# A change to a kernel

A Trainium2 kernel in raw Bass. Each change is traced through the code before it is run; then its result is given, and at the end why.

## The inputs

From the reference program:

~~~python
kernel_name = 'mk_decoder_preln_d2_seqx_r8_9543f6'
~~~

The reference program's inputs, by name, type and shape:

~~~text
x: float32 [8, 128, 256]
ctx_2048: float32 [8, 128, 256]
itok_BxS_0_1023: int32 [8, 128]
L0_attn_w_query: float32 [256, 2048]
L0_attn_wkv_a: float32 [256, 128]
L0_attn_wkv_b: float32 [64, 3072]
L0_attn_kv_norm_w: float32 [64]
L0_attn_out_proj_w: float32 [2048, 256]
L0_xattn_W_kvc: float32 [256, 64]
L0_xattn_W_dq: float32 [256, 96]
L0_xattn_W_uq: float32 [96, 2048]
L0_xattn_W_qr: float32 [96, 1024]
L0_xattn_W_uk: float32 [64, 2048]
L0_xattn_W_kr: float32 [64, 64]
L0_xattn_W_uv: float32 [64, 2048]
L0_xattn_W_o: float32 [2048, 256]
L0_ffn_gate_w: float32 [32, 256]
L0_ffn_gate_b: float32 [32]
L0_ffn_w_gate: float32 [32, 256, 128]
L0_ffn_b_gate: float32 [32, 128]
L0_ffn_w_up: float32 [32, 256, 128]
L0_ffn_b_up: float32 [32, 128]
L0_ffn_w_down: float32 [32, 128, 256]
L0_ffn_b_down: float32 [32, 256]
L1_attn_norm_w: float32 [256]
L1_attn_in_proj_w: float32 [1024, 256]
L1_attn_conv_w: float32 [512, 1, 4]
L1_attn_conv_b: float32 [512]
L1_attn_x_proj_w: float32 [33, 512]
L1_attn_dt_w: float32 [512, 1]
L1_attn_dt_b: float32 [512]
L1_attn_A_log: float32 [512, 16]
L1_attn_D_param: float32 [512]
L1_attn_out_proj_w: float32 [256, 512]
L1_xattn_w: float32 [256]
L1_xattn_u: float32 [256]
L1_ffn_w1: float32 [1024, 256]
L1_ffn_w2: float32 [256, 1024]
~~~

## The kernel

This version passes the check below. Parts that the changes do not touch are left out, as marked.

~~~python
import concourse.bass as bass
from concourse import mybir
from contextlib import ExitStack
fp32 = mybir.dt.float32
bf16 = mybir.dt.bfloat16
i32 = mybir.dt.int32
u32 = mybir.dt.uint32
ALU = mybir.AluOpType
ACT = mybir.ActivationFunctionType
AX = mybir.AxisListType
P = 128
NB = 8
D = 256
DC = D // P
T = NB * P
# ... lines 16 to 19 left out
QC = 96
VH = 128
E = 32
TOPK = 4
I = 128
NBLK = 64
# ... lines 26 to 35 left out
class Chain:
    def __init__(self, eng, sem):
        self.eng, self.sem, self.base, self.n = eng, sem, 0, 0
    def mark(self, ins):
        ins.then_inc(self.sem, 1)
        self.n += 1
    def wait(self):
        self.eng.wait_ge(self.sem, self.base + self.n)
    def link(self, ins):
        self.mark(ins)
        self.wait()
    def enter(self, i, per):
        self.before, self.per = self.n, per
        self.base, self.n = self.n + i * per, 0
    def leave(self, rounds):
        assert self.n == self.per, (self.n, self.per)
        self.base, self.n = 0, self.before + rounds * self.per
def decoder(nc, a, out):
    ctx = ExitStack()
    with ctx:
        def sem(name):
            return nc.alloc_semaphore(name=name)
        WORDS = 53200
        arena = ctx.enter_context(nc.sbuf_tensor("arena", [P, WORDS], fp32))
        ps = ctx.enter_context(nc.psum_tensor("ps", [P, 8, 512], fp32))
# ... lines 61 to 63 left out
        def view(at, n, pat=None, dt=fp32, parts=P, **dims):
            assert at + n <= WORDS, (at, n)
            v = arena[0:parts, at:at + n]
            if dt is not fp32:
                v = v.bitcast(dt)
            return v.rearrange(pat, **dims) if pat else v
# ... lines 70 to 73 left out
        at = 6144
        ident = view(at, P); at += P
# ... lines 76 to 89 left out
        rstd, both = scales[:, 0], scales[:, 1]
# ... lines 91 to 96 left out
        A0 = W0 + 16384
# ... lines 98 to 101 left out
        for name, base, kc, cw in (("A", A0, P, DC), ("X", X0, QC, 1)):
            o = base
            L = {"kc": kc, "chunks": cw}
# ... lines 105 to 144 left out
        class Norm:
# ... lines 146 to 184 left out
            def pool_mean_square(self, eng, step, dst):
                eng.wait_ge(self.rstd_ready, 2 * len(self.parts))
                eng.tensor_tensor(dst, rstd, rstd, ALU.mult).then_inc(step, 1)
                eng.wait_ge(step, 1)
                eng.tensor_tensor(dst, dst, mv[:, :, 1], ALU.mult).then_inc(step, 1)
# ... lines 190 to 200 left out
            def act(self, eng, scale=None, pairs=(0, NB // 2), into=None):
                for k in range(*pairs):
                    eng.wait_ge(self.hT_done, k + 1)
                    src = ps[:, self.banks[k % 2], :].rearrange("p (b c t) -> p c b t", b=2, c=DC)
                    dst = hT[:, :, k * D:(k + 1) * D].rearrange("p c (b t) -> p c b t", b=2)
# ... lines 206 to 209 left out
                    elif scale is None:
                        eng.activation(dst, src, ACT.Copy).then_inc(self.hT_ready, 1)
# ... lines 212 to 241 left out
        def dve_keys(eng, ch, L, K, rms):
            for half in range(2):
# ... lines 244 to 267 left out
                ch.wait()
# ... lines 269 to 277 left out
        def act_key_tokens(eng, L, K):
            eng.wait_ge(K.tok_done, 1)
            eng.activation(L["kvn"], ps[:, 4, :].rearrange("p (b r) -> p b r", b=NB), ACT.Copy).then_inc(K.tok, 1)
        loads = {}
        def load(eng, name, dst, src):
            if name not in loads:
                loads[name] = [sem("ld_" + name), 0]
            loads[name][1] += 16
            eng.dma_start(dst, src).then_inc(loads[name][0], 16)
        def loaded(eng, *names):
            for n in names:
                eng.wait_ge(loads[n][0], loads[n][1])
# ... lines 290 to 298 left out
        LA, LX = layer["A"], layer["X"]
        with nc.Block() as block:
# ... lines 301 to 331 left out
            def _(eng):
                eng.memset(ident, 0.0).then_inc(s_const, 1)
# ... lines 334 to 348 left out
                eng.tensor_copy(ident_b, ident).then_inc(s_const, 1)
# ... lines 350 to 353 left out
            def _(eng):
                ch = Chain(eng, s_ch1)
                eng.wait_ge(kr_done, 1)
                src = ps[:, 0, 0:256].rearrange("p (c m) -> p c m", c=DC)
                for k, dst in enumerate((LX["wkv"][:, 0, :, R:P], LX["wkv"][:, 1, :, 0:R],
                                         LX["wkv"][:, 2, :, 0:R], LX["wkv"][:, 2, :, R:P])):
                    eng.tensor_copy(dst, src[:, :, R * (k // 2):R * (k // 2) + R]).then_inc(kr_ready, 1)
# ... lines 361 to 371 left out
                for b in range(NB):
                    eng.tensor_scalar(maskX[:, b, :], maskX[:, b, :], small[:, 16 + b:17 + b], None,
                                      ALU.subtract).then_inc(s_seg, 1)
# ... lines 375 to 383 left out
                for n in range(H):
                    L, p = (LX, n) if n < 8 else (LA, n - 8)
                    eng.wait_ge(vo_done, n + 1)
                    eng.tensor_copy(L["wvo"][R:P, p, :], ps[R:P, 2 + n % 2, D:2 * D]).then_inc(vo_odd, 1)
            @block.scalar
            def _(eng):
                act_key_tokens(eng, LX, keysX)
                for g in range(2):
                    eng.wait_ge(absX_done, g + 1)
                    for e in range(2):
                        dst = LX["wq"][0:QC, 0, 8 * g:8 * g + 8].rearrange("p (q e) m -> p q (e m)", e=2)
                        src = ps[0:QC, 2 + g, :].rearrange("p (q e r) -> p q e r", q=4, e=2)
# ... lines 396 to 398 left out
                for k in range(4):
# ... lines 400 to 403 left out
                    for e in range(2):
                        dst = LA["wq"][:, c, 8 * g:8 * g + 8].rearrange("p (q e) m -> p q (e m)", e=2)
                        src = ps[:, k % 2, :].rearrange("p (q e r) -> p q e r", q=4, e=2)
# ... lines 407 to 409 left out
                for n in range(H):
                    L, p = (LX, n) if n < 8 else (LA, n - 8)
                    eng.wait_ge(vo_done, n + 1)
                    eng.activation(L["wvo"][0:R, p, :], ps[0:R, 2 + n % 2, 0:D], ACT.Copy).then_inc(vo_even, 1)
# ... lines 414 to 467 left out
        def near(b, g, off):
            g += off
            return (b - 1, g + 4) if g < 0 else (b + 1, g - 4) if g > 3 else (b, g)
# ... lines 471 to 475 left out
        def pipeline(eng, rounds, stages, ahead, behind):
            for off, emit in ahead:
                emit(0, off)
            four(stages, 0, True, False)
            with eng.Fori(1, rounds - 1) as b:
                four(stages, b, False, False)
            four(stages, rounds - 1, False, True)
            for off, emit in behind:
                emit(rounds - 1, off)
        swap_pairs = [k ^ 1 for k in range(32)]
        def attention(tag, L, scale, mask, per_batch_mask, prefetch, norm, tail_pe, tail_act):
# ... lines 487 to 496 left out
            src = hT if chunks == DC else L["qc"].unsqueeze(1)
# ... lines 498 to 574 left out
            def dve_softmax(eng, b, g):
# ... lines 576 to 581 left out
                eng.tensor_tensor(sm[:, d], ps[:, psS + d, :].rearrange("p (h t) -> p h t", h=GH),
                                  m.unsqueeze(1).to_broadcast([P, GH, P]), ALU.add).then_inc(masked, 1)
                eng.wait_ge(masked, s + 1)
                eng.tensor_reduce(mx[:, d], sm[:, d], AX.X, ALU.max).then_inc(mx_ready, 1)
# ... lines 586 to 591 left out
            def dve_normalise(eng, b, g):
# ... lines 593 to 597 left out
                eng.tensor_tensor(un[:, d], ps[:, psU, 0:GH * R].rearrange("p (h r) -> p h r", h=GH),
                                  rinv[:, d].unsqueeze(2).to_broadcast([P, GH, R]), ALU.mult).then_inc(un_ready, 1)
            def dve_residual(eng, b):
                eng.wait_ge(o_done, 4 * b + 4)
                eng.tensor_tensor(x[:, bass.ds(b, 1), :].rearrange("p a f -> p (a f)"),
                                  x[:, bass.ds(b, 1), :].rearrange("p a f -> p (a f)"),
                                  ps[:, psO, 0:D], ALU.add).then_inc(res_ready, 1)
# ... lines 605 to 614 left out
            def act_probs(eng, b, g):
# ... lines 616 to 619 left out
                eng.activation(prT[:, d, :], ps[:, psT, :], ACT.Copy).then_inc(prT_ready, 1)
            def act_values(eng, b, g):
# ... lines 622 to 625 left out
                eng.activation(uT[:, d], ps[:, psV, 0:D].rearrange("p (a s) -> p a s", a=2),
                               ACT.Copy).then_inc(uT_ready, 1)
            with nc.Block() as block:
# ... lines 629 to 670 left out
                def _(eng):
                    RO = lambda b, g: pool_rotate(eng, b, g)
                    pipeline(eng, NB, [(3, RO)], [(0, RO), (1, RO), (2, RO)], [])
# ... lines 674 to 677 left out
        wgu = view(W0, 16384, "p (c e m) -> p c e m", c=DC, e=E)
        hd = nc.dram_tensor("tokens", (T, D), fp32).ap()
        ys = nc.dram_tensor("expert_out", (NBLK * P, D), fp32).ap()
        def prefetch_up(eng):
            for e in range(0, E, 8):
                for c in range(DC):
                    load(eng, "wgu", wgu[:, c, e:e + 8], a["E_gu"][:, c, e:e + 8])
# ... lines 685 to 691 left out
                               start=c == 0, stop=c == DC - 1)
            t.then_inc(qc_done, 1)
        def act_latents(eng, k):
            eng.wait_ge(qc_done, k + 1)
            eng.activation(LX["qc"][0:QC, k * 512:(k + 1) * 512], ps[0:QC, 2 + k, :], ACT.Copy).then_inc(qc_ready, 1)
# ... lines 697 to 707 stand in the diff
        lg_done = sem("logits_done")
        tokens_out = sem("tokens_out")
        def pe_logits(eng, k):
            for b in range(4 * k, 4 * k + 4):
                eng.wait_ge(normM.hT_ready, b // 2 + 1)
                dst = ps[:, 2 + k, (b % 4) * E:(b % 4 + 1) * E]
                for c in range(DC):
                    eng.matmul(dst, hT[:, c, b * P:(b + 1) * P], gate_w[:, c, :], start=c == 0, stop=False)
                t = eng.matmul(dst, ones[0:1, :], gate_b[0:1, :], start=False, stop=True)
            t.then_inc(lg_done, 1)
        attention("X", LX, float(VH + R) ** -0.5, maskX, True, prefetch_down, normM, pe_logits, lambda eng, k: None)
        o = X0
        top = view(o, 64, "p (b k) -> p b k", b=NB); o += 64
        topi = view(o, 64, "p (b k) -> p b k", dt=u32, b=NB); o += 64
        idxf = view(o, 32, "p (b k) -> p b k", b=NB); o += 32
        gw = view(o, 32, "p (b k) -> p b k", b=NB); o += 32
        gsum = view(o, NB); o += NB
        iotaE = view(o, E); o += E
        iotaJ = view(o, NBLK); o += NBLK
        pick = view(o, 1024, "p (n e) -> p n e", e=E); o += 1024
        prod = view(o, 1024, "p (n e) -> p n e", e=E); o += 1024
# ... lines 729 to 732 left out
        incl = view(o, E); o += E
        base = view(o, E); o += E
        place = view(o, 256, "p (b e) -> p b e", b=NB); o += 256
        slot = view(o, 32); o += 32
        slot_i = view(o, 32, dt=i32); o += 32
# ... lines 738 to 744 stand in the diff
        at_blk = view(o, 1024, "p (m j) -> p m j", dt=bf16, m=NB * TOPK); o += 1024
        id_blk = view(o, 2048, "p (e m j) -> p e m j", dt=bf16, e=2, m=NB * TOPK); o += 2048
        tok_lo = view(o, NBLK); o += NBLK
        blk = view(o, 32); o += 32
        assert o <= 51104
        tok_i = small[:, 0:NBLK + 1].bitcast(i32)
        iotaT, iotaP = small[:, 64:65], small[:, 128:256]
        tok_u = small[:, 68:72].bitcast(i32)
        s_iota, s_sel = sem("iota_ready"), sem("sel_ready")
        pos_done = sem("positions_done")
        s_route, w_exp = sem("route_step"), sem("gate_exp")
        memb_ready, owner_ready = sem("memb_ready"), sem("owner_ready")
# ... lines 757 to 771 stand in the diff
                eng.iota(iotaE, pattern=[[1, E]], base=0, channel_multiplier=0,
                         allow_small_or_imprecise_dtypes=True).then_inc(s_iota, 1)
                eng.iota(iotaJ, pattern=[[1, NBLK]], base=0, channel_multiplier=0,
                         allow_small_or_imprecise_dtypes=True).then_inc(s_iota, 1)
                eng.iota(iotaP, pattern=[[1, P]], base=0, channel_multiplier=0,
# ... lines 777 to 783 left out
                eng.memset(sel[0:3 * E], 0.0).then_inc(s_sel, 1)
                for m in range(3):
                    eng.wait_ge(s_sel, m + 2)
                    eng.affine_select(out=sel[0:3 * E], in_=sel[0:3 * E], compare_op=ALU.not_equal, fill=1.0,
# ... lines 788 to 790 left out
            def _(eng):
                ch = Chain(eng, s_route)
# ... lines 793 to 803 left out
                eng.tensor_tensor(gw, top[:, :, 0:TOPK], top[:, :, 0:1].to_broadcast([P, NB, TOPK]),
                                  ALU.subtract).then_inc(neg_top, 1)
                ch.wait()
# ... lines 807 to 836 left out
                ch.wait()
# ... lines 838 to 841 left out
                for k in range(4):
                    ns = slice(8 * k, 8 * k + 8)
                    eng.tensor_tensor(at_pos[:, ns], slot[:, ns].unsqueeze(2).to_broadcast([P, 8, P]),
                                      iotaP.unsqueeze(1).to_broadcast([P, 8, P]), ALU.is_equal).then_inc(map_in, 1)
                ch.link(eng.tensor_scalar(cmp, incl, iotaT, None, ALU.is_le))
                ch.link(eng.tensor_reduce(owner, cmp, AX.X, ALU.add))
                eng.tensor_scalar(owner, owner, E - 1.0, None, ALU.min).then_inc(owner_ready, 1)
                eng.wait_ge(w_exp, 1)
                ch.link(eng.tensor_reduce(gsum, gw, AX.X, ALU.add))
                ch.link(eng.reciprocal(gsum, gsum))
                eng.tensor_tensor(gw, gw, gsum.unsqueeze(2).to_broadcast([P, NB, TOPK]), ALU.mult).then_inc(gw_ready, 1)
                eng.wait_ge(map_done, 2)
                eng.tensor_copy(owner_i[0:1, :], ps[0:1, 7, 0:NBLK]).then_inc(map_ready, 1)
                ch.link(eng.tensor_copy(tok_lo, ps[:, 6, 0:NBLK]))
                eng.scalar_tensor_tensor(tok_i[:, 0:NBLK], ps[:, 6, NBLK:2 * NBLK], float(P), tok_lo, ALU.mult,
# ... lines 857 to 859 left out
            def _(eng):
                eng.wait_ge(neg_top, 1)
                eng.activation(gw, gw, ACT.Exp).then_inc(w_exp, 1)
            @block.tensor
            def _(eng):
# ... lines 865 to 868 left out
                for n in range(NB * TOPK):
                    if n % 8 == 0:
                        eng.wait_ge(map_in, 1 + NB + n // 8 + 1)
                    t = eng.matmul(ps[:, 6, 0:2 * NBLK], at_pos[:, n], id_blk[:, :, n],
                                   start=n == 0, stop=n == NB * TOPK - 1)
                t.then_inc(map_done, 1)
                eng.wait_ge(owner_ready, 1)
                eng.matmul(ps[0:1, 7, 0:NBLK], owner, ident[:, 0:NBLK], start=True, stop=True).then_inc(map_done, 1)
# ... lines 877 to 1026 stand in the diff
        w1q = view(o, 1024, "p (k m) -> p k m", dt=bf16, k=DC); o += 1024
        w2q = view(o, 1024, "p (k m) -> p k m", dt=bf16, k=IC); o += 1024
        wab, wcl, wsc = view(o, 2), view(o + 2, 2), view(o + 4, 2)
        wab_ready, wsum_done, s_wq = sem("wab_ready"), sem("wsum_done"), sem("ternary_step")
        HALVES = ((0, NB // 2), (NB // 2, NB))
# ... lines 1032 to 1039 left out
        def scales_in(eng, ch, k):
            some = slice(*HALVES[k])
# ... lines 1042 to 1046 left out
        def scales_root(eng, k):
            some = slice(*HALVES[k])
            eng.wait_ge(roots_in, k + 1)
            eng.activation(roots[:, :, some], roots[:, :, some], ACT.Sqrt).then_inc(roots_ready, 1)
        def scales_out(eng, ch, k):
            some = slice(*HALVES[k])
# ... lines 1053 to 1055 left out
            for b in range(*HALVES[k]):
                eng.tensor_scalar(h[:, b, :], x[:, b, :], mv[:, b, 0:1], both[:, b:b + 1], ALU.subtract,
# ... lines 1058 to 1064 left out
        with nc.Block() as block:
            @block.sync
            def _(eng):
                load(eng, "vecs", vecs[:, 0:98], a["M_vec"])
                load(eng, "w_in", w_in, a["M_in"])
                eng.wait_ge(gathered[3], 16 * TOPK)
                load(eng, "w1", w1, a["F_w1"])
                eng.wait_ge(gathered[4], 16 * TOPK)
                load(eng, "w2", w2, a["F_w2"])
            @block.scalar
            def _(eng):
                scales_root(eng, 0)
                loaded(eng, "vecs")
                normS.act(eng, nw, pairs=(0, 2))
                for k, w in enumerate((w1, w2)):
                    loaded(eng, f"w{k + 1}")
                    eng.activation(magnitude[:, k], w.rearrange("p k m -> p (k m)"), ACT.Abs,
# ... lines 1082 to 1087 stand in the diff
                for m in range(4):
                    project_half(eng, m, 0)
                eng.wait_ge(wab_ready, 2)
                eng.matmul(ps[:, 3, 0:2], ones, wab, start=True, stop=True).then_inc(wsum_done, 1)
            @block.gpsimd
            def _(eng):
                for n in range(NB * TOPK):
                    eng.indirect_dma_start(yg[:, n, :], None, ys,
                                           bass.IndirectOffsetOnAxis(ap=slot_i[:, n:n + 1].bitcast(u32), axis=0)
                                           ).then_inc(gathered[n // TOPK], 16)
            @block.vector
            def _(eng):
# ... lines 1100 to 1105 stand in the diff
                        ch.link(eng.scalar_tensor_tensor(x[:, b], yg[:, b * TOPK + k], gw[:, b, k:k + 1], x[:, b],
                                                         ALU.mult, ALU.add))
                    normS.dve_stats(eng, b)
                    if b == HALVES[0][1] - 1:
                        normS.dve_variance(eng, 0)
# ... lines 1111 to 1114 left out
                cw_.link(eng.tensor_scalar(wcl, ps[:, 3, 0:2], 1.0 / (D * INNER), 1e-5, ALU.mult, ALU.max))
# ... lines 1116 to 1129 left out
        assert o <= 45440
# ... lines 1131 to 1156 left out
        with nc.Block() as block:
# ... lines 1158 to 1165 left out
            def _(eng):
# ... lines 1167 to 1174 left out
                for c in range(CT):
                    eng.tensor_scalar(diagD[:, c], ident, Dp[:, c:c + 1], None, ALU.mult).then_inc(diag_ready, 1)
# ... lines 1177 to 1223 left out
            def _(eng):
                scales_root(eng, 1)
                normS.act(eng, nw, pairs=(2, 4))
                for c in range(CT):
                    eng.wait_ge(in_done, c + 1)
                    r = 2 * c
                    eng.activation(padded[c][:, :, PAD:], ps[:, r:r + 2, :].rearrange("p k (b t) -> p (k b) t", b=4),
                                   ACT.Copy).then_inc(xi_ready, 1)
# ... lines 1232 to 1242 left out
                for c in range(CT):
# ... lines 1244 to 1246 left out
                    else:
                        eng.wait_ge(conv_pool, KCONV - 1)
                        eng.activation(xc[:, c], taps[0], ACT.Silu, bias=cb[:, c:c + 1]).then_inc(xc_ready, 1)
# ... lines 1250 to 1258 left out
                for c in range(CT):
                    eng.wait_ge(s_actm, 2 * CT)
                    eng.activation(ez[c], ez[c], ACT.Ln, bias=1.0).then_inc(sp_ready, 1)
                for c in (2, 3):
                    gate_in(c)
                for c in range(CT):
                    eng.wait_ge(dtuT_done, c + 1)
                    r = DTUT_BANK[c]
                    eng.activation(dtuT[:, :, c, :], ps[:, r:r + 2, :].rearrange("p k (b m) -> p (k b) m", b=4),
                                   ACT.Copy).then_inc(dtuT_ready, 1)
            @block.vector
            def _(eng):
# ... lines 1271 to 1276 left out
                cs.wait()
# ... lines 1278 to 1347 left out
        with nc.Block() as block:
            @block.sync
            def _(eng):
                eng.wait_ge(c_stored, 16)
                for i in range(2 * ST):
# ... lines 1353 to 1355 left out
                    eng.dma_start(Csb[i % 4], c_rows[n:n + 1, :].to_broadcast([P, T])).then_inc(c_in[i % 4], 16)
# ... lines 1357 to 1406 left out
            def _(eng):
# ... lines 1408 to 1415 left out
                def scaled(i, first, end):
# ... lines 1417 to 1421 left out
                    for b in range(first, end):
                        eng.activation(sT[:, j % 2, b, :], dtuT[:, b, 2 * cp:2 * cp + 2, :].rearrange("p c m -> p (c m)"),
                                       ACT.Copy, scale=B_tok[:, b, n:n + 1]).then_inc(sT_ready, 1)
# ... lines 1425 to 1430 left out
            def _(eng):
# ... lines 1432 to 1445 left out
                def gate(c):
# ... lines 1447 to 1488 left out
        with nc.Block() as block:
# ... lines 1490 to 1502 left out
            def _(eng):
                for b in range(NB + 1):
                    if b < NB:
                        eng.wait_ge(op_done, b + 1)
                        eng.tensor_tensor(x[:, b], x[:, b], ps[:, 4 + b % 4, 0:D], ALU.add).then_inc(op_ready, 1)
# ... lines 1508 to 1529 left out
        with nc.Block() as block:
            @block.gpsimd
            def _(eng):
# ... lines 1533 to 1537 left out
                def exponents(c):
                    w = {n: W[n][c] for n in names}
                    eng.wait_ge(op_scanned, c + 1)
                    eng.tensor_tensor(w["e2"][:, :, 1:], w["kp"][:, :, 1:], w["op"][:, :, 1:],
                                      ALU.subtract).then_inc(pre["e2"], 1)
                    eng.wait_ge(no_ready, c + 1)
                    eng.tensor_tensor(w["a1"][:, :, 1:], w["op"][:, :, 0:P], w["no"][:, :, 1:],
                                      ALU.subtract).then_inc(pre["a1"], 1)
                def values(c):
# ... lines 1547 to 1550 left out
                    eng.tensor_tensor(W["tmp"][c][:, :, 1:], W["e1"][c][:, :, 1:], v, ALU.mult).then_inc(tmp_ready, 1)
# ... lines 1552 to 1574 left out
            def _(eng):
# ... lines 1576 to 1578 left out
                for c in range(DC):
# ... lines 1580 to 1587 left out
                    eng.scalar_tensor_tensor(w["a2"][:, :, 1:], o_prev, w_, o_now, ALU.add,
                                             ALU.subtract).then_inc(pre["a2"], 1)
                    eng.scalar_tensor_tensor(w["no"][:, :, 1:], k, u_, o_prev, ALU.add, ALU.max).then_inc(no_ready, 1)
                    eng.wait_ge(no_ready, c + 1)
                    eng.scalar_tensor_tensor(w["e1"][:, :, 1:], k, u_, w["no"][:, :, 1:], ALU.add,
                                             ALU.subtract).then_inc(pre["e1"], 1)
                for c in range(DC):
# ... lines 1595 to 1607 left out
                    eng.tensor_tensor(num, num, w["tmp"][:, :, 1:], ALU.add).then_inc(num_ready, 1)
# ... lines 1609 to 1619 left out
                for b in range(NB + 1):
                    if b < NB:
                        eng.wait_ge(yT_done, b + 1)
                        eng.tensor_tensor(x[:, b], x[:, b], ps[:, 2 + b % 4, 0:D], ALU.add).then_inc(xw_ready, 1)
# ... lines 1624 to 1668 left out
        with nc.Block() as block:
# ... lines 1670 to 1676 left out
            def _(eng):
                normF.pool_mean_square(eng, r1_ready, ss1)
                eng.tensor_scalar(ss1, ss1, 1e-24 / D, None, ALU.max).then_inc(r1_ready, 1)
                eng.wait_ge(r1_ready, 3)
                eng.tensor_tensor(r1, ss1, neg_half.to_broadcast([P, NB]), ALU.pow).then_inc(r1_ready, 1)
# ... lines 1682 to 1687 left out
            def _(eng):
# ... lines 1689 to 1693 left out
                for first, end in ((0, 2), (2, NB)):
                    for b in range(first, end):
                        ch.mark(eng.tensor_scalar(hn[:, b], h[:, b], r1[:, b:b + 1], sc1[:, b:b + 1], ALU.mult, ALU.mult))
                    ch.wait()
# ... lines 1698 to 1719 left out
            def _(eng):
                def turned(k):
                    (first, end), bank = TURNS[k]
                    eng.wait_ge(hqT_done, k + 1)
                    eng.activation(hqT[:, first:end], bank.rearrange("p (b k t) -> p b k t", k=DC, t=P),
                                   ACT.Copy).then_inc(hqT_ready, 1)
                def inner_turned(b):
# ... lines 1727 to 1729 left out
                    eng.activation(gqT[:, b % 2], psb[:, 6, :].rearrange("p (k t) -> p k t", k=IC),
                                   ACT.Copy).then_inc(gqT_ready, 1)
# ... lines 1732 to 1749 left out
            def _(eng):
                def turn(k):
                    (first, end), bank = TURNS[k]
                    eng.wait_ge(hq_ready, end)
                    if k == 2:
                        eng.wait_ge(hqT_ready, 1)
                    for b in range(first, end):
                        for c in range(DC):
                            at = (b - first) * D + c * P
                            t = eng.transpose(bank[:, at:at + P], hq[:, b, c * P:(c + 1) * P], ident_b)
                    t.then_inc(hqT_done, 1)
# ... lines 1761 to 1770 left out
                def down(b):
                    d = b % 2
                    eng.wait_ge(gq_ready, b + 1)
                    if b:
                        eng.wait_ge(gqT_ready, b)
                    for k in range(IC):
                        t = eng.transpose(psb[:, 6, k * P:(k + 1) * P], gq[:, d, k * P:(k + 1) * P], ident_b)
                    t.then_inc(gqT_done, 1)
                    eng.wait_ge(gqT_ready, b + 1)
                    if b:
                        eng.wait_ge(x_ready, b)
                    for k in range(IC):
                        t = eng.matmul(ps[:, 7, 0:D], gqT[:, d, k], w2q[:, k, :], start=k == 0, stop=k == IC - 1)
                    t.then_inc(down_done, 1)
# ... lines 1785 to 1794 left out
def kernel(**inputs):
# ... lines 1796 to 1801 left out
    def put(name, v):
        arrays[name] = np.ascontiguousarray(v)
# ... lines 1804 to 1814 left out
        one = np.ones_like(c)
# ... lines 1816 to 1818 left out
    put("ctxT", chunked(g["ctx_2048"].reshape(T, D).T))
    put("seg", g["itok_BxS_0_1023"].T)
    wq = g["L0_attn_w_query"].reshape(D, H, 2, R)
    put("A_qnT", wq[:, :, 0].transpose(2, 1, 0))
    pe = wq[:, :, 1].reshape(DC, P, H, R).transpose(1, 0, 2, 3)
    put("A_qr", pe.reshape(P, DC, H // 2, 2 * R))
    wkvb = g["L0_attn_wkv_b"].reshape(R, H, R + VH)
    put("A_kbT", wkvb[:, :, :R].transpose(2, 1, 0))
    vT = wkvb[:, :, R:].transpose(2, 1, 0)
    put("A_vT", np.concatenate([vT, vT], -1))
    put("A_o", g["L0_attn_out_proj_w"].reshape(H, VH, D).transpose(1, 0, 2))
    kva = chunked(g["L0_attn_wkv_a"])
    kc, kp = kva[..., :R], kva[..., R:]
    put("A_wkv", np.stack([np.concatenate([kc, kp], -1), np.concatenate([kp, kc], -1),
                           np.concatenate([kp[..., swap]] * 2, -1)], 1))
    put("A_norm", np.concatenate([g["L0_attn_kv_norm_w"]] * 2).reshape(P, 1))
    put("X_kvcT", g["L0_xattn_W_kvc"].T)
    put("X_kr2", np.concatenate([g["L0_xattn_W_kr"][:, paired], g["L0_xattn_W_kr"][:, paired[swap]]], -1))
    put("X_kvc", chunked(g["L0_xattn_W_kvc"]))
    put("X_uqT", g["L0_xattn_W_uq"].reshape(QC, H, VH).transpose(2, 1, 0))
    put("X_ukT", g["L0_xattn_W_uk"].reshape(R, H, VH).transpose(2, 1, 0))
    vT = g["L0_xattn_W_uv"].reshape(R, H, VH).transpose(2, 1, 0)
    put("X_vT", np.concatenate([vT, vT], -1))
    put("X_o", g["L0_xattn_W_o"].reshape(H, VH, D).transpose(1, 0, 2))
    qr = g["L0_xattn_W_qr"].reshape(QC, H, R)[..., paired]
    put("X_qr", qr.reshape(QC, H // 2, 2 * R))
    put("X_dq", chunked(g["L0_xattn_W_dq"]))
    gu = np.concatenate([g["L0_ffn_w_gate"], g["L0_ffn_w_up"]], -1)
    put("E_gu", gu.reshape(E, DC, P, 2 * I).transpose(2, 1, 0, 3))
# ... lines 1848 to 1855 stand in the diff
    put("M_dt", chunked(np.repeat(xp[:, 2 * ST:], P, -1)))
    put("M_out", chunked(g["L1_attn_out_proj_w"].T))
    col = lambda v: v.reshape(-1, P).T
    put("M_vec", np.concatenate([chunked(g["L1_attn_conv_w"].reshape(DI, KCONV)).reshape(P, CT * KCONV),
# ... lines 1860 to 1862 left out
    put("W_u", col(g["L1_xattn_u"]))
    put("W_w", col(g["L1_xattn_w"]))
    put("F_w1", chunked(g["L1_ffn_w1"].T))
    put("F_w2", chunked(g["L1_ffn_w2"].T))
# ... lines 1867 to 1869 left out
    out = nc.dram_tensor("out_x", (P, NB, D), fp32, kind="ExternalOutput").ap()
# ... lines 1871 to 1873 left out
~~~

## The check

Each version is built for the chip and then run in the instruction-level simulator with its race detector on. The run must end, and the outputs must be finite and agree with the reference within bounds. A version can fail by a data race, a semaphore race, a deadlock, NaN or inf, wrong values, a read of memory that it has not written, or a refusal by the build. The simulator fills memory that was never written with NaN and refuses most reads of bytes that still belong to an earlier tile.

## Change 1, to the kernel above

~~~diff
--- before.py
+++ after.py
@@ -697,11 +697,13 @@
         attention("A", LA, float(P) ** -0.5, maskA, False, prefetch_up, normX, pe_latents, act_latents)
         wdn = view(A0, 8192, "p (e m) -> p e m", e=E)
         sel = view(51104, 2048, "p (e m) -> p e m", dt=bf16, e=E)
-        bias_f = view(A0 + 10240, 512)
-        bias_b = view(A0 + 10752, 256, dt=bf16)
+        bias_gu = view(A0 + 10240, 2 * E, "p (e k) -> p e k", k=2)
+        bias_dn = view(A0 + 10304, D)
+        weightT = view(A0 + 10560, 256, "p (g t) -> p g t", g=2)
         def prefetch_down(eng):
             load(eng, "wdn", wdn, a["E_dn"])
-            load(eng, "bias", bias_f[0:3 * E, :], a["E_bias"])
+            load(eng, "bias", bias_gu, a["E_bias"])
+            load(eng, "bias_dn", bias_dn, a["E_bias_dn"])
             for b in range(NB):
                 eng.wait_ge(normM.h_ready, b + 1)
                 eng.dma_start(hd[b * P:(b + 1) * P], h[:, b]).then_inc(tokens_out, 16)
@@ -738,7 +740,6 @@
         cmp = view(o, E); o += E
         owner = view(o, 1); o += 1
         owner_i = view(o, NBLK, dt=i32); o += NBLK
-        biastmp = view(o, 256, dt=bf16); o += 256
         assert o <= K0
         o = K0
         at_pos = view(o, 2048, "p (m t) -> p m t", dt=bf16, m=NB * TOPK); o += 2048
@@ -757,15 +758,6 @@
         gw_ready, s_top = sem("gate_weights_ready"), sem("top_step")
         neg_top = sem("neg_top")
         map_in, map_done, map_ready = sem("map_in"), sem("map_done"), sem("map_ready")
-        SPLIT_STEPS = 6
-        def split3(eng, ch, dst, src, tmp):
-            n = 3 * E
-            ch.link(eng.tensor_copy(dst[0:n], src[0:n]))
-            ch.link(eng.tensor_tensor(src[0:n], src[0:n], dst[0:n], ALU.subtract))
-            ch.mark(eng.tensor_copy(dst[E:2 * E], src[E:2 * E]))
-            ch.link(eng.tensor_copy(tmp[0:n], src[0:n]))
-            ch.link(eng.tensor_tensor(src[2 * E:n], src[2 * E:n], tmp[2 * E:n], ALU.subtract))
-            ch.link(eng.tensor_copy(dst[2 * E:n], src[2 * E:n]))
         with nc.Block() as block:
             @block.gpsimd
             def _(eng):
@@ -877,150 +869,174 @@
         o = K0
         xin = view(o, 1024, "p (u f) -> p u f", u=4); o += 1024
         xinT = view(o, 512, "p (d c t) -> p d c t", d=2, c=DC); o += 512
+        wcur = view(o, 1024, "p (d c m) -> p d c m", d=2, c=DC); o += 1024
         gate = view(o, 256, "p (d m) -> p d m", d=2); o += 256
         sig = view(o, 256, "p (d m) -> p d m", d=2); o += 256
         up = view(o, 256, "p (d m) -> p d m", d=2); o += 256
         act_ = view(o, 256, "p (d m) -> p d m", d=2); o += 256
-        actT = view(o, 256, "p (d m) -> p d m", d=2); o += 256
         yout = view(o, 1024, "p (u f) -> p u f", u=4); o += 1024
+        spread = view(o, 256, "p (b e) -> p b e", b=NB); o += 256
+        assert o <= 51104
         x_in = [sem(f"block_in{u}") for u in range(4)]
-        bias_step = sem("bias_step")
-        tok_ready = sem("block_tokens")
         y_out = [sem(f"block_out{u}") for u in range(4)]
-        xT_done, xT_ready, gu_done, gate_ready = sem("xT_done"), sem("xT_ready"), sem("gu_done"), sem("gate_ready")
-        up_ready, sig_ready, gs_ready, act_ready = sem("up_ready"), sem("sig_ready"), sem("gs_ready"), sem("act_ready")
-        aT_done, aT_ready, dn_done, y_ready = sem("aT_done"), sem("aT_ready"), sem("dn_done"), sem("y_ready")
+        xT_done, xT_ready, w_ready, gu_done = sem("xT_done"), sem("xT_ready"), sem("block_weights"), sem("gu_done")
+        gate_ready, up_ready, sig_ready = sem("gate_ready"), sem("up_ready"), sem("sig_ready")
+        gs_ready, act_ready, dn_done, y_ready = sem("gs_ready"), sem("act_ready"), sem("dn_done"), sem("y_ready")
+        bias_step, spread_step = sem("bias_step"), sem("spread_step")
+        wT_done, wT_ready = sem("gate_weightsT_done"), sem("gate_weightsT")
         def early(b, n, s):
             return isinstance(b, int) and s < n
         with nc.Block() as block:
             @block.gpsimd
             def _(eng):
-                def LD(i, u):
-                    s, (i1, v) = 4 * i + u, near(i, u, 1)
-                    if not early(i1, 4, s + 1):
-                        eng.wait_ge(x_in[v], 16 * i1)
-                    if not early(i, 4, s):
+                for s in range(NBLK):
+                    u = s % 4
+                    if s >= 4:
                         eng.wait_ge(xT_done, s - 3)
-                    eng.wait_ge(tok_ready, s + 1)
-                    eng.tensor_copy(tok_u[:, v:v + 1], tok_i[:, bass.ds(s + 1, 1)]).then_inc(tok_ready, 1)
                     eng.indirect_dma_start(xin[:, u], None, hd,
-                                           bass.IndirectOffsetOnAxis(ap=tok_u[:, u:u + 1].bitcast(u32), axis=0)
+                                           bass.IndirectOffsetOnAxis(ap=tok_i[:, s:s + 1].bitcast(u32), axis=0)
                                            ).then_inc(x_in[u], 16)
-                eng.tensor_copy(tok_u[:, 0:1], tok_i[:, 0:1]).then_inc(tok_ready, 1)
-                pipeline(eng, NBLK // 4, [(4, LD)], [(u, LD) for u in range(4)], [])
             @block.sync
             def _(eng):
-                def SR(i, u):
-                    s = 4 * i + u
+                for s in range(NBLK):
+                    u = s % 4
                     eng.wait_ge(y_ready, s + 1)
-                    eng.dma_start(ys[bass.ds(s * P, P), :], yout[:, u]).then_inc(y_out[u], 16)
-                pipeline(eng, NBLK // 4, [(-3, SR)], [], [(u, SR) for u in range(1, 4)])
+                    eng.dma_start(ys[s * P:(s + 1) * P, :], yout[:, u]).then_inc(y_out[u], 16)
                 for u in range(4):
                     eng.wait_ge(y_out[u], 16 * (NBLK // 4))
             @block.tensor
             def _(eng):
-                loaded(eng, "wgu", "wdn")
-                def TX(i, u):
-                    s, d = 4 * i + u, u % 2
-                    eng.wait_ge(x_in[u], 16 * i + 16)
-                    if not early(i, 2, s):
+                def turn(s):
+                    d, u = s % 2, s % 4
+                    eng.wait_ge(x_in[u], 16 * (s // 4) + 16)
+                    if s >= 2:
                         eng.wait_ge(xT_ready, s - 1)
                     for c in range(DC):
                         t = eng.transpose(ps[:, d, c * P:(c + 1) * P], xin[:, u, c * P:(c + 1) * P], ident)
                     t.then_inc(xT_done, 1)
-                e_up, e_mid, e_low, e_down = (eng.alloc_register(n) for n in ("e_up", "e_mid", "e_low", "e_down"))
-                def OW(i, u):
-                    eng.reg_load(e_up, owner_i[0:1, bass.ds(4 * i + u, 1)])
-                def SH(i, u):
-                    eng.reg_mov(e_down, e_low)
-                    eng.reg_mov(e_low, e_mid)
-                    eng.reg_mov(e_mid, e_up)
-                eng.reg_mov(e_mid, 0)
-                eng.reg_mov(e_low, 0)
-                def GU(i, u):
-                    s, d = 4 * i + u, u % 2
-                    e = eng.snap(e_up, min_val=0, max_val=E - 1)
+                def gate_up(s):
+                    d = s % 2
                     eng.wait_ge(xT_ready, s + 1)
-                    if not early(i, 2, s):
-                        eng.wait_ge(gate_ready, s - 1)
+                    eng.wait_ge(w_ready, s + 1)
+                    if s >= 2:
                         eng.wait_ge(up_ready, s - 1)
-                    for c in range(DC):
-                        eng.matmul(ps[:, 2 + d, 0:2 * I], xinT[:, d, c, :],
-                                   wgu[:, c, bass.ds(e, 1), :].rearrange("p a m -> p (a m)"), start=c == 0, stop=False)
-                    eng.matmul(ps[:, 2 + d, 0:2 * I], sel[0:3 * E, bass.ds(e, 1), :].rearrange("p a m -> p (a m)"),
-                               bias_b[0:3 * E, 0:2 * I], start=False, stop=True).then_inc(gu_done, 1)
-                def TA(i, u):
-                    s, d = 4 * i + u, u % 2
+                    for k in range(2):
+                        for c in range(DC):
+                            t = eng.matmul(ps[:, 2 + d, k * I:(k + 1) * I], wcur[:, d, c, k * I:(k + 1) * I],
+                                           xinT[:, d, c, :], start=c == 0, stop=c == DC - 1)
+                    t.then_inc(gu_done, 1)
+                e_next, e_down = eng.alloc_register("e_next"), eng.alloc_register("e_down")
+                def down(s):
+                    d = s % 2
+                    e = eng.snap(e_down, min_val=0, max_val=E - 1)
                     eng.wait_ge(act_ready, s + 1)
-                    if not early(i, 2, s):
-                        eng.wait_ge(aT_ready, s - 1)
-                    eng.transpose(ps[:, 4 + d, 0:P], act_[:, d], ident).then_inc(aT_done, 1)
-                def DN(i, u):
-                    s, d = 4 * i + u, u % 2
-                    e = eng.snap(e_down, min_val=0, max_val=E - 1)
-                    eng.wait_ge(aT_ready, s + 1)
-                    if not early(i, 2, s):
+                    if s >= 2:
                         eng.wait_ge(y_ready, s - 1)
-                    eng.matmul(ps[:, 6 + d, 0:D], actT[:, d], wdn[:, bass.ds(e, 1), :].rearrange("p a m -> p (a m)"),
-                               start=True, stop=False)
-                    eng.matmul(ps[:, 6 + d, 0:D], sel[0:3 * E, bass.ds(e, 1), :].rearrange("p a m -> p (a m)"),
-                               bias_b[0:3 * E, 2 * I:2 * I + D], start=False, stop=True).then_inc(dn_done, 1)
-                eng.wait_ge(bias_step, SPLIT_STEPS)
-                pipeline(eng, NBLK // 4, [(2, TX), (-2, DN), (1, GU), (0, SH), (2, OW), (0, TA)],
-                         [(0, OW), (0, TX), (1, TX), (0, GU), (0, SH), (1, OW)], [(2, DN), (3, SH), (3, DN)])
+                    eng.matmul(ps[:, 6 + d, 0:D], act_[:, d], wdn[:, bass.ds(e, 1), :].rearrange("p a m -> p (a m)"),
+                               start=True, stop=True).then_inc(dn_done, 1)
+                loaded(eng, "wgu", "wdn")
+                eng.reg_load(e_next, owner_i[0:1, 0:1])
+                eng.wait_ge(spread_step, 2)
+                for g in range(2):
+                    t = eng.transpose(ps[:, 4, g * P:(g + 1) * P],
+                                      spread[:, 4 * g:4 * g + 4].rearrange("p b e -> p (b e)"), ident)
+                t.then_inc(wT_done, 1)
+                turn(0)
+                turn(1)
+                gate_up(0)
+                for s in range(NBLK + 1):
+                    if s + 2 < NBLK:
+                        turn(s + 2)
+                    if s >= 1:
+                        down(s - 1)
+                    if s < NBLK:
+                        eng.reg_mov(e_down, e_next)
+                    if s + 1 < NBLK:
+                        eng.reg_load(e_next, owner_i[0:1, s + 1:s + 2])
+                        gate_up(s + 1)
             @block.scalar
             def _(eng):
-                def XT(i, u):
-                    s, d = 4 * i + u, u % 2
+                def tokens(s):
+                    d = s % 2
                     eng.wait_ge(xT_done, s + 1)
-                    if not early(i, 2, s):
+                    if s >= 2:
                         eng.wait_ge(gu_done, s - 1)
                     eng.activation(xinT[:, d], ps[:, d, 0:D].rearrange("p (c t) -> p c t", c=DC),
                                    ACT.Copy).then_inc(xT_ready, 1)
-                def SG(i, u):
-                    s, d = 4 * i + u, u % 2
+                def sigmoid(s):
+                    d = s % 2
                     eng.wait_ge(gate_ready, s + 1)
-                    if not early(i, 2, s):
+                    if s >= 2:
                         eng.wait_ge(gs_ready, s - 1)
                     eng.activation(sig[:, d], gate[:, d], ACT.Sigmoid, scale=1.702).then_inc(sig_ready, 1)
-                def AT(i, u):
-                    s, d = 4 * i + u, u % 2
-                    eng.wait_ge(aT_done, s + 1)
-                    if not early(i, 2, s):
-                        eng.wait_ge(dn_done, s - 1)
-                    eng.activation(actT[:, d], ps[:, 4 + d, 0:P], ACT.Copy).then_inc(aT_ready, 1)
-                pipeline(eng, NBLK // 4, [(2, XT), (1, SG), (0, AT)], [(0, XT), (1, XT), (0, SG)], [])
+                def rows(s):
+                    u = s % 4
+                    eng.wait_ge(dn_done, s + 1)
+                    if s >= 4:
+                        eng.wait_ge(y_out[u], 16 * (s // 4))
+                    eng.activation(yout[:, u], ps[:, 6 + s % 2, 0:D], ACT.Copy).then_inc(y_ready, 1)
+                eng.wait_ge(wT_done, 1)
+                eng.activation(weightT, ps[:, 4, 0:2 * P].rearrange("p (g t) -> p g t", g=2), ACT.Copy).then_inc(wT_ready, 1)
+                tokens(0)
+                tokens(1)
+                sigmoid(0)
+                for s in range(NBLK + 1):
+                    if s + 2 < NBLK:
+                        tokens(s + 2)
+                    if s >= 1:
+                        rows(s - 1)
+                    if s + 1 < NBLK:
+                        sigmoid(s + 1)
             @block.vector
             def _(eng):
-                ch = Chain(eng, bias_step)
-                loaded(eng, "bias")
-                split3(eng, ch, bias_b, bias_f, biastmp)
-                def GL(i, u):
-                    s, d = 4 * i + u, u % 2
+                e_w = [eng.alloc_register(f"e_w{k}") for k in range(3)]
+                def owner_of(s):
+                    return eng.snap(e_w[s % 3], min_val=0, max_val=E - 1)
+                def weights(s):
+                    eng.reg_load(e_w[s % 3], owner_i[0:1, s:s + 1])
+                    if s >= 2:
+                        eng.wait_ge(gu_done, s - 1)
+                    eng.tensor_copy(wcur[:, s % 2], wgu[:, :, bass.ds(owner_of(s), 1), :].rearrange("p c a m -> p c (a m)")
+                                    ).then_inc(w_ready, 1)
+                def limits(s):
+                    d, e = s % 2, owner_of(s)
                     eng.wait_ge(gu_done, s + 1)
-                    eng.tensor_scalar(gate[:, d], ps[:, 2 + d, 0:I], 7.0, None, ALU.min).then_inc(gate_ready, 1)
-                    eng.tensor_scalar(up[:, d], ps[:, 2 + d, I:2 * I], 1.0, 8.0, ALU.add, ALU.min).then_inc(up_ready, 1)
-                def GS(i, u):
-                    s, d = 4 * i + u, u % 2
+                    if s >= 2:
+                        eng.wait_ge(sig_ready, s - 1)
+                    eng.tensor_scalar(gate[:, d], ps[:, 2 + d, 0:I], bias_gu[:, bass.ds(e, 1), 0], 7.0, ALU.add,
+                                      ALU.min).then_inc(gate_ready, 1)
+                    eng.tensor_scalar(up[:, d], ps[:, 2 + d, I:2 * I], bias_gu[:, bass.ds(e, 1), 1], 8.0, ALU.add,
+                                      ALU.min).then_inc(up_ready, 1)
+                def gated(s):
+                    d = s % 2
                     eng.wait_ge(sig_ready, s + 1)
                     eng.tensor_tensor(gate[:, d], gate[:, d], sig[:, d], ALU.mult).then_inc(gs_ready, 1)
                     eng.wait_ge(gs_ready, s + 1)
-                    if not early(i, 2, s):
-                        eng.wait_ge(aT_done, s - 1)
+                    if s >= 2:
+                        eng.wait_ge(dn_done, s - 1)
                     eng.scalar_tensor_tensor(act_[:, d], up[:, d], -6.0, gate[:, d], ALU.max,
                                              ALU.mult).then_inc(act_ready, 1)
-                def YO(i, u):
-                    s = 4 * i + u
-                    eng.wait_ge(dn_done, s + 1)
-                    if not early(i, 4, s):
-                        eng.wait_ge(y_out[u], 16 * i)
-                    eng.tensor_copy(yout[:, u], ps[:, 6 + u % 2, 0:D]).then_inc(y_ready, 1)
-                pipeline(eng, NBLK // 4, [(1, GL), (-2, YO), (1, GS)], [(0, GL), (0, GS)], [(2, YO), (3, YO)])
+                loaded(eng, "wgu", "bias")
+                eng.tensor_scalar(bias_gu[:, :, 1], bias_gu[:, :, 1], 1.0, None, ALU.add).then_inc(bias_step, 1)
+                weights(0)
+                eng.tensor_tensor(prod, pick, gw.rearrange("p b k -> p (b k)").unsqueeze(2).to_broadcast([P, NB * TOPK, E]),
+                                  ALU.mult).then_inc(spread_step, 1)
+                eng.wait_ge(spread_step, 1)
+                eng.tensor_reduce(spread, prod.rearrange("p (b k) e -> p b e k", b=NB), AX.X, ALU.add).then_inc(spread_step, 1)
+                weights(1)
+                eng.wait_ge(bias_step, 1)
+                limits(0)
+                gated(0)
+                for s in range(NBLK - 1):
+                    if s + 2 < NBLK:
+                        weights(s + 2)
+                    limits(s + 1)
+                    gated(s + 1)
         first_layer.close()
         yg = view(W0, 8192, "p (n f) -> p n f", f=D)
         gathered = [sem(f"gathered{b}") for b in range(NB)]
         magnitude = view(W0 + 8192, 4096, "p (k m) -> p k m", k=2)
-        s_comb = sem("combine_step")
+        s_comb, bias_done = sem("combine_step"), sem("down_bias_done")
         w1 = view(A0, 2048, "p (k m) -> p k m", k=DC)
         w2 = view(A0 + 2048, 2048, "p (k m) -> p k m", k=IC)
         o = 6144 + 2 * P
@@ -1082,6 +1098,12 @@
                                    accum_out=wab[:, k:k + 1]).then_inc(wab_ready, 1)
             @block.tensor
             def _(eng):
+                for b in range(NB):
+                    rows = slice((b % 4) * E, (b % 4 + 1) * E)
+                    t = eng.matmul(ps[:, b, 0:D], weightT[rows, b // 4], bias_dn[rows],
+                                   start=True, stop=True)
+                    if b % 2:
+                        t.then_inc(bias_done, 1)
                 normS.pe(eng, tiles=HALVES[0])
                 loaded(eng, "w_in")
                 eng.wait_ge(normS.hT_ready, 2)
@@ -1100,6 +1122,11 @@
                 ch = Chain(eng, s_comb)
                 cw_ = Chain(eng, s_wq)
                 cs = Chain(eng, s_scale)
+                for k in range(NB // 2):
+                    eng.wait_ge(bias_done, k + 1)
+                    two = x[:, 2 * k:2 * k + 2]
+                    ch.mark(eng.tensor_tensor(two, two, ps[:, 2 * k:2 * k + 2, 0:D], ALU.add))
+                ch.wait()
                 for b in range(NB):
                     eng.wait_ge(gathered[b], 16 * TOPK)
                     for k in range(TOPK):
@@ -1848,8 +1875,8 @@
     put("E_dn", g["L0_ffn_w_down"].transpose(1, 0, 2))
     put("E_gate", chunked(g["L0_ffn_gate_w"].T))
     put("E_gate_b", g["L0_ffn_gate_b"].reshape(1, E))
-    bias = np.concatenate([g["L0_ffn_b_gate"], g["L0_ffn_b_up"], g["L0_ffn_b_down"]], -1)
-    put("E_bias", np.concatenate([bias] * 3))
+    put("E_bias", np.stack([g["L0_ffn_b_gate"].T, g["L0_ffn_b_up"].T], -1))
+    put("E_bias_dn", np.concatenate([g["L0_ffn_b_down"]] * 4))
     put("M_in", chunked(g["L1_attn_in_proj_w"].T))
     xp = g["L1_attn_x_proj_w"].T
     put("M_bc", chunked(np.concatenate([xp[:, :2 * ST]] * 3, -1)))
~~~

### Trace

1. Hunks in order.
 - Views at `A0 + 10240`: `bias_f`/`bias_b` become `bias_gu` (64 words), `bias_dn` (256) and `weightT` (256). A second load, "bias_dn", is issued by `prefetch_down`.
 - `biastmp` and `split3` go.
 - Expert block: the rolled pipeline becomes 64 unrolled steps. The gate/up product comes out transposed from `wcur`. New are `spread`, `weightT`, the transposes of `spread` into bank 4, and `w_ready`, `spread_step`, `wT_done`, `wT_ready`. The semaphores `aT_*` and `tok_ready` go.
 - Combine block, PE: eight K=32 matmuls into banks 0..7, with `bias_done`.
 - Combine block, DVE: four adds into `x`.
 - Host: `E_bias` becomes (128, 32, 2) and `E_bias_dn` becomes (128, 256).

2. Space. The old views ran from `A0+10240` to `A0+11008`; the new ones end at `A0+10816`, inside that range. From K0 the sum is 1024+512+1024+4·256+1024+256 = 4864 words. The routing layout at the same K0 takes 2048+1024+2048+64+32 = 5216 under its own `assert o <= 51104`, so 4864 fits.

3. Shapes and values.
 - `wcur[:, d, c, k*I:(k+1)*I]` is [128, 128] stationary and `xinT[:, d, c, :]` is moving, so the output is [intermediate, token].
 - `bias_gu[:, e, 0]` is then one value per partition, as a pointer scalar needs.
 - The up half gets +1.0 once, under `bias_step`, and `limits(0)` comes after `eng.wait_ge(bias_step, 1)`. The limits 7, 8 and -6 are the old ones.
 - `act_` is already [m, t], so it serves directly as lhsT for `wdn`.
 - In `gate_up`, the k=1 `start` clears the bits of bank 2+d after group k=0 is finished. The Trainium skill's PSUM page says only bits are cleared, not data, and no later matmul adds onto k=0's columns. The values stand.

4. Down bias.
 - `spread[t, b, e]` sums `pick * gw` over the four choices. The lines that fill `pick` are left out.
 - The transpose of `spread[:, 4g:4g+4]` puts row (b%4)·32+e on the partitions and t on the free axis.
 - `weightT[rows, b // 4]` is thus [32, 128], matched by 32 rows of `bias_dn`, which holds four copies of the [32, 256] bias. The product is [token, D]. Starts at 0/32/64/96 are legal row positions.
 - Each b has its own bank, so different row tiles never share one.

5. Do the unrolled loops deadlock?
 - First trips: PE does turn(0), turn(1), gate_up(0) on `w_ready` 1; DVE does weights(0), weights(1), limits(0) on `gu_done` 1; ACT sigmoid(0) gets `gate_ready` 1.
 - PE s=0: turn(2) needs `xT_ready` 1; gate_up(1) needs `xT_ready` 2 and `w_ready` 2.
 - PE s=1: turn(3), down(0) on `act_ready` 1, then gate_up(2) on `w_ready` 3 and `up_ready` 1. weights(3-1) needs only `gu_done` 1.
 - Middle, s=10: down(9) needs `act_ready` 10. gated(9) needs `sig_ready` 10 and `dn_done` 8, which down(7) gave at s=8. rows(9) needs `y_out[1]` ≥ 32, given by steps 1 and 5.
 - End: s=63 issues down(62); s=64 issues down(63), and rows(63) follows on ACT. Sync waits 16·16 = 256 per `y_out[u]`, which 16 stores give. No cycle appears.

6. Reuse inside that block.
 - `wcur[s%2]` is rewritten only after `gu_done` s-1, hence after gate_up(s-2) read it.
 - gate_up dropped its wait on `gate_ready`. Before gate_up(s), down(s-2) waited `act_ready` s-1, and that follows sigmoid(s-2), which waited `gate_ready`. The bank is free.
 - `act_[d]` is guarded by `dn_done` s-1 and `sig[d]` by `gs_ready` s-1. `gate[d]` is guarded against ACT's read by `sig_ready` s-1.
 - For `xin[u]`, `xT_done` s-3 shows that block s-4 was turned. That also puts the previous `x_in[u]` wait before the new increment, so no two gathers share that semaphore in flight.

7. Registers. `e_w[s % 3]`: weights(3) overwrites slot 0 after limits(0). On PE, `e_down` takes `e_next` after down(s-1) has used it: at s=1, down(0) sees owner 0. Whether 128 snaps on DVE fit the register supply is not shown, nor is the handling of a register-held pointer scalar; neither can be settled from the printed lines.

8. Every new load needs something that orders it before its reader. Who orders the write of `bias_dn`?
 - Writer: `load(eng, "bias_dn", bias_dn, a["E_bias_dn"])`, which raises only `ld_bias_dn` by 16.
 - Readers: `eng.matmul(ps[:, b, 0:D], weightT[rows, b // 4], bias_dn[rows], ...)` at the head of the combine block's PE stream.
 - Search for a wait: PE in the expert block has `loaded(eng, "wgu", "wdn")`; DVE has `loaded(eng, "wgu", "bias")`; PE in the combine block has `loaded(eng, "w_in")`, after the matmuls. `ld_bias_dn` is a separate semaphore, because `load` makes one per name. No printed line waits for it.

9. Does something else close step 8?
 - "bias" is issued just before on the same queue, and the `hd` stores come after it with `tokens_out`. The Trainium skill's DMA page says completion is not FIFO per issuing engine, and that only the full 16 means that all data landed. From that alone, a later store's completion proves nothing about `bias_dn`.
 - A block boundary may line up engines, but the page puts the completion signal in the semaphore, and no engine holds this one. The old code waited with `loaded(eng, "bias")` for its whole bias array; the split moved the down part under a name without a waiter.
 - A generic wait over all of `loads` in unseen lines is not excluded, but none is printed. In time the transfer almost surely lands long before the read, so the values would be right; the order is what is missing.

10. Remaining places.
 - `weightT` is written by ACT before rows(63), whose `y_ready` sync consumes through the store. Its read lies in the next block, so it is ordered.
 - The DVE adds wait `bias_done` k+1. The increment sits on the odd-b matmul, and matmuls complete in program order, so banks 2k and 2k+1 are both written. `ch.wait()` precedes the gathered accumulation into `x`.
 - Whether `w_in` overlaps `weightT` is in unseen lines.

11. Weighing. Arithmetic, banks, slots and waits of the unrolled loops hold. The one certain gap in the printed lines is the DMA write of `bias_dn` against the PE read in the combine block, with `ld_bias_dn` never waited on. It holds on every schedule and the race detector should report it, unless it counts queue order as completion order. Register supply is a lesser risk. The forecast is a data race on `bias_dn`.

Verdict before the run: it fails with a data race (chance of passing: 27 in 100).

### Result

The version passed the check. It also gave the right result on a Trainium2 chip.

## Why change 1 passed

A near version failed with a data race:

~~~text
PsumBankConflict: PSUM bank conflict (core 0): PE WRITE(ps) and the earlier PE WRITE(ps) both use PSUM bank 0, partitions 0-31, and nothing orders them: the earlier instruction is PE instruction #2095 and engine PE is only synchronized with PE instructions through #2094. PSUM collision: two Tensor Engine matmuls from different row tiles (stationary operands at SBUF partitions 0 and 32, tiling mode 32x128) write the same PSUM bank quadrant (partitions 0-127 and 0-127) without ordering. The PE array runs different row tiles of one tiling mode concurrently; on trn2 this is NRT error 1004 (PSUM_COLLISION) at 4 or more fp32 columns per matmul and silently wrong sums at 1-2 columns.
[cut]
~~~

From that version to this one:

~~~diff
--- before.py
+++ after.py
@@ -1101,5 +1101,5 @@
                 for b in range(NB):
                     rows = slice((b % 4) * E, (b % 4 + 1) * E)
-                    t = eng.matmul(ps[:, b // 2, (b % 2) * D:(b % 2 + 1) * D], weightT[rows, b // 4], bias_dn[rows],
+                    t = eng.matmul(ps[:, b, 0:D], weightT[rows, b // 4], bias_dn[rows],
                                    start=True, stop=True)
                     if b % 2:
@@ -1125,6 +1125,6 @@
                 for k in range(NB // 2):
                     eng.wait_ge(bias_done, k + 1)
-                    two = x[:, 2 * k:2 * k + 2].rearrange("p b f -> p (b f)")
-                    ch.mark(eng.tensor_tensor(two, two, ps[:, k], ALU.add))
+                    two = x[:, 2 * k:2 * k + 2]
+                    ch.mark(eng.tensor_tensor(two, two, ps[:, 2 * k:2 * k + 2, 0:D], ALU.add))
                 ch.wait()
                 for b in range(NB):
~~~

The likeliest break is the down bias. Its eight matmuls contract over only 32 rows, `rows = slice((b % 4) * E, (b % 4 + 1) * E)`, so successive ones use different row tiles. The line `t = eng.matmul(ps[:, b, 0:D], weightT[rows, b // 4], bias_dn[rows],` gives each b its own bank, 0 to 7.

The near version wrote `ps[:, b // 2, (b % 2) * D:(b % 2 + 1) * D]`. There b=0 and b=1 shared bank 0 in disjoint columns, from stationary partitions 0 and 32. The message names that bank and those row tiles. Disjoint columns do not help: by the message and the Trainium skill's PSUM page, two row tiles of one tiling mode may not write one bank quadrant unordered.

The DVE reads `ps[:, 2 * k:2 * k + 2, 0:D]` after `eng.wait_ge(bias_done, k + 1)`. The increment sits on the odd matmul only. The skill's TensorE page says concurrent matmuls complete in program order, so the even bank is written too.

What orders the load of `bias_dn` before its read is not visible. A block boundary, a generic wait in unseen lines, or the checker's treatment of queue order may do it; no run distinguishes them, and the passes do not prove it for the chip.

The trace in hindsight. The end of step 9, "the order is what is missing", and step 11 carried the wrong forecast. Step 8's finding, "No printed line waits for it", is accurate. Step 11 turned it into "the one certain gap", holding "on every schedule", although step 9 had left a generic wait in unseen lines open and had set the block boundary aside without knowing its effect. It assumed, without support, that `nc.Block()` boundaries contribute nothing under the checker, and kept queue order as its only exception. Step 10 had leaned on such a boundary itself: it called `weightT` ordered because its read lies in the next block, and no printed line waits for `wT_ready`. The printed code shows several `with nc.Block() as block:` boundaries between `load(eng, "bias_dn", bias_dn, a["E_bias_dn"])` and its read, so the supported verdict was an open question, not a certain race. The skill's DMA page does say that completion is not FIFO per issuing engine, but its example is a later DMA on fewer SDMA engines than the earlier one, so step 9's "proves nothing" is not a finding about these transfers.

Step 4 had the decisive point right: "Each b has its own bank, so different row tiles never share one." Step 10's reading of the odd-b increment holds too. The recounted sums, 4864 and 5216 words, are correct.

To carry over. When a change adds matmuls that contract over 32-row slices at different start partitions, check that no two unordered ones of one tiling mode write the same PSUM bank quadrant, disjoint columns included. A missing named wait for a DMA in code split over several blocks is an open question until the effect of the block boundary and of queue order is known.
